# A change to a kernel

A Trainium2 kernel in raw Bass for eight cores. Each change is traced through the code before it is run; then its result is given, and at the end why.

## The inputs

From the reference program:

~~~python
kernel_name = 'mk_prb_d1_jaxref_2048_6b2b9b'
def setup_inputs(seed: int = 0):
    np.random.seed(seed)
    _w = jnp.asarray
    def _L0_attn_setup():
        import jax, jax.numpy as jnp
        import numpy as np
        B, S, DM = (2, 2048, 2048)
        H, KVH, HD = (16, 4, 128)
        REP = H // KVH
        ROPE_BASE = 10000.0
        EPS = 1e-06
        def _rope_tables(seq_len, dim):
            inv_freq = 1.0 / ROPE_BASE ** (jnp.arange(0, dim, 2, dtype=jnp.float32) / dim)
            t = jnp.arange(seq_len, dtype=jnp.float32)
            freqs = jnp.outer(t, inv_freq)
            emb = jnp.concatenate([freqs, freqs], -1)
            return (jnp.cos(emb), jnp.sin(emb))
        def _rotate_half(x):
            d = x.shape[-1] // 2
            return jnp.concatenate([-x[..., d:], x[..., :d]], axis=-1)
        key = jax.random.key(seed)
        k0, k1, k2, k3, k4 = jax.random.split(key, 5)
        w = lambda k, o, i: jax.random.normal(k, (o, i), jnp.float32) * (1.0 / np.sqrt(i))
        return {'x': jax.random.normal(k0, (B, S, DM), jnp.float32), 'Wq': w(k1, H * HD, DM), 'Wk': w(k2, KVH * HD, DM), 'Wv': w(k3, KVH * HD, DM), 'Wo': w(k4, DM, H * HD)}
    _L0_attn_in = _L0_attn_setup()
    def _L0_ffn_setup():
        import jax, jax.numpy as jnp
        import numpy as np
        E = 8
        TOP_K = 2
        H = 2048
        I = 1408
        SI = 5632
        key = jax.random.key(seed)
        ks = jax.random.split(key, 9)
        s = lambda fan_in: 1.0 / np.sqrt(fan_in)
        return {'hidden_states': jax.random.normal(ks[0], (4, 2048, H), dtype=jnp.float32), 'router_w': jax.random.normal(ks[1], (E, H), dtype=jnp.float32) * s(H), 'w_gate': jax.random.normal(ks[2], (E, H, I), dtype=jnp.float32) * s(H), 'w_up': jax.random.normal(ks[3], (E, H, I), dtype=jnp.float32) * s(H), 'w_down': jax.random.normal(ks[4], (E, I, H), dtype=jnp.float32) * s(I), 'sw_gate': jax.random.normal(ks[5], (H, SI), dtype=jnp.float32) * s(H), 'sw_up': jax.random.normal(ks[6], (H, SI), dtype=jnp.float32) * s(H), 'sw_down': jax.random.normal(ks[7], (SI, H), dtype=jnp.float32) * s(SI), 'shared_gate_w': jax.random.normal(ks[8], (H,), dtype=jnp.float32) * s(H)}
    _L0_ffn_in = _L0_ffn_setup()
    _d = {
        "L0_attn_x": _L0_attn_in["x"],
        "L0_attn_Wq": _L0_attn_in["Wq"],
        "L0_attn_Wk": _L0_attn_in["Wk"],
        "L0_attn_Wv": _L0_attn_in["Wv"],
        "L0_attn_Wo": _L0_attn_in["Wo"],
        "L0_ffn_router_w": _L0_ffn_in["router_w"],
        "L0_ffn_w_gate": _L0_ffn_in["w_gate"],
        "L0_ffn_w_up": _L0_ffn_in["w_up"],
        "L0_ffn_w_down": _L0_ffn_in["w_down"],
        "L0_ffn_sw_gate": _L0_ffn_in["sw_gate"],
        "L0_ffn_sw_up": _L0_ffn_in["sw_up"],
        "L0_ffn_sw_down": _L0_ffn_in["sw_down"],
        "L0_ffn_shared_gate_w": _L0_ffn_in["shared_gate_w"],
    }
    _x0 = _d["L0_attn_x"]
    _d["L0_attn_x"] = jax.random.normal(jax.random.fold_in(jax.random.key(seed), 1), (4, 2048, 2048), dtype=_x0.dtype)
    del _x0
    return _d
~~~

## The kernel

This version passes the check below. Parts that the changes do not touch are left out, as marked.

~~~python
import contextlib
import numpy as np
import concourse.bass as bass
import concourse.mybir as mybir
from concourse.bass_utils import run_bass_kernel_spmd
F32 = mybir.dt.float32
BF16 = mybir.dt.bfloat16
I32 = mybir.dt.int32
AF = mybir.ActivationFunctionType
ALU = mybir.AluOpType
AX = mybir.AxisListType
B, S, DM = 4, 2048, 2048
H, KVH, HD = 16, 4, 128
NT = 1024
TCH = NT // 128
ICH = DM // 128
NE, IFF, SI = 8, 1408, 5632
IFCH = IFF // 128
NUNIT = 12
LN_EPS = 1e-5
ATT_EPS = 1e-6
ROPE_BASE = 10000.0
N_PK, N_Q, N_K = 2 * KVH, 2 * H, 2 * KVH
ROPE_LAG = 3
VM = 384
NFULL = 2 * NT // VM
def visit_sizes():
    sizes = [VM] * NFULL
    j = NFULL
    while True:
        worst = max([min(VM - 1, (2 * NT - VM * full) // (j - full + 1))
                     for full in range(NFULL + 1) if 1 <= j - full + 1 <= NE])
        if worst <= 0:
            return sizes
        sizes.append((worst + 7) // 8 * 8)
        j += 1
        if j - NFULL + 1 > NE:
            return sizes
VSIZE = visit_sizes()
NV = len(VSIZE)
VSUB = [(n + 127) // 128 for n in VSIZE]
VROW = [128 * sum(VSUB[:j]) for j in range(NV + 1)]
NSLOT = VROW[NV]
NU = SI // IFF
PIECE = 2048
THIRD = [(0, 4), (4, 8), (8, 11)]
NRING = 11
RATE = 0.325
def make_schedule():
    routed = [("rx", 0, s) for s in range(VSUB[0])]
    for j in range(NV):
        routed += [("rg", j, i) for i in range(IFCH)]
        for ft in range(4):
            routed.append(("rd", j, ft))
            if j + 1 < NV and ft < VSUB[j + 1]:
                routed.append(("rx", j + 1, ft))
    shared = []
    for u in range(NU):
        shared += [("sg", u, i) for i in range(IFCH)] + [("sd", u, ft) for ft in range(4)]
    def cost(step):
        kind, a, _ = step
        if kind == "rx":
            return 2.0, 0.0
        if kind == "rg":
            return 32 * max(VSIZE[a] / 2.25, 60.0) / 1000, 2.1
        if kind == "rd":
            return VSUB[a] * IFCH * 0.228, 2.88
        return (14.6, 2.1) if kind == "sg" else (20.1, 2.88)
    order, took, moved = [], 0.0, 0.0
    ri = si = 0
    while ri < len(routed):
        us, mb = cost(routed[ri])
        if (si and moved + mb <= RATE * 1000 * (took + us) / 1000 + 6.0) or si >= len(shared) - 9:
            order.append(routed[ri])
            ri += 1
        else:
            us, mb = cost(shared[si])
            order.append(shared[si])
            si += 1
        took += us
        moved += mb
    ct = 0
    while si < len(shared):
        if shared[si] == ("sd", NU - 1, 0):
            order += [("cb", c, 0) for c in range(ct, TCH)]
            ct = TCH
        order.append(shared[si])
        si += 1
        for _ in range(2):
            if ct < TCH:
                order.append(("cb", ct, 0))
                ct += 1
    return order
SCHED = make_schedule()
STEP_GROUPS = [{"rx": 2, "rg": 2, "rd": VSUB[a] if k == "rd" else 0, "sg": 4, "sd": 4, "cb": 0}[k] for k, a, _ in SCHED]
STEP_PIECES = [{"rx": 0, "rg": 2, "rd": 3, "sg": 2, "sd": 3, "cb": 0}[k] for k, _, _ in SCHED]
GROUP0 = [sum(STEP_GROUPS[:n]) for n in range(len(SCHED) + 1)]
PIECE0 = [sum(STEP_PIECES[:n]) for n in range(len(SCHED) + 1)]
PIECE_READ = []
for _n, (_k, _a, _b) in enumerate(SCHED):
    _g = GROUP0[_n]
    if _k == "rg":
# ... lines 103 to 105 left out
    elif _k in ("rd", "sd"):
        PIECE_READ += [GROUP0[_n + 1]] * 3
LAST_ROUTED = max(n for n, s in enumerate(SCHED) if s[0] == "rd")
C_E8, C_LT, C_CE7, C_JV, C_RW, C_EI, C_CT = 0, 8, 72, 80, 80 + NV, 80 + 2 * NV, 88 + 2 * NV
N_CONST = 88 + 2 * NV + 34
def build_program():
    nc = bass.Bass("TRN2", target_bir_lowering=False, dynamic_dma_scratch_size=4096)
    d_x = nc.dram_tensor("x_main", [NT, DM], F32, kind="ExternalInput")
    d_xp = nc.dram_tensor("x_prefix", [NT, DM], F32, kind="ExternalInput")
    d_wq = nc.dram_tensor("wq_oc", [H * 128, DM], F32, kind="ExternalInput")
    d_wk = nc.dram_tensor("wk_oc", [KVH * 128, DM], F32, kind="ExternalInput")
    d_wv = nc.dram_tensor("wv_p", [128, ICH * 512], F32, kind="ExternalInput")
    d_wo = nc.dram_tensor("wo_fq", [4 * 128, 16 * 512], F32, kind="ExternalInput")
    d_rtT = nc.dram_tensor("rtT", [128, ICH * NE], F32, kind="ExternalInput")
    d_wgu = nc.dram_tensor("w_gate_up", [NE * IFCH * 2 * 128, PIECE], F32, kind="ExternalInput")
    d_wda = nc.dram_tensor("w_down_a", [NE * 4 * 2 * 128, PIECE], F32, kind="ExternalInput")
    d_wdb = nc.dram_tensor("w_down_b", [NE * 4 * 128, 1536], F32, kind="ExternalInput")
    d_swgu = nc.dram_tensor("sw_gate_up", [NU * IFCH * 2 * 128, PIECE], F32, kind="ExternalInput")
    d_swda = nc.dram_tensor("sw_down_a", [NU * 4 * 2 * 128, PIECE], F32, kind="ExternalInput")
    d_swdb = nc.dram_tensor("sw_down_b", [NU * 4 * 128, 1536], F32, kind="ExternalInput")
    d_sgT = nc.dram_tensor("sgT", [128, ICH], F32, kind="ExternalInput")
    d_cos = nc.dram_tensor("cosT", [128, NT], F32, kind="ExternalInput")
    d_sin = nc.dram_tensor("sinT", [128, NT], F32, kind="ExternalInput")
    d_cosp = nc.dram_tensor("cosTp", [128, NT], F32, kind="ExternalInput")
    d_sinp = nc.dram_tensor("sinTp", [128, NT], F32, kind="ExternalInput")
    d_mask = nc.dram_tensor("maskJI", [128, 128], F32, kind="ExternalInput")
    d_id32 = nc.dram_tensor("id32", [128, 128], F32, kind="ExternalInput")
    d_rmat = nc.dram_tensor("rmat", [128, 128], F32, kind="ExternalInput")
    d_tri = nc.dram_tensor("tri", [128, 128], F32, kind="ExternalInput")
    d_const = nc.dram_tensor("route_const", [128, N_CONST], F32, kind="ExternalInput")
    d_pmask = nc.dram_tensor("pmask", [128, 1], F32, kind="ExternalInput")
    d_out = nc.dram_tensor("out", [NT, DM], F32, kind="ExternalOutput")
    d_xn = nc.dram_tensor("xn_rows", [NT, DM], BF16, kind="Internal")
    d_xg = nc.dram_tensor("x_slots", [NSLOT, DM], BF16, kind="Internal")
    d_y = nc.dram_tensor("y_slots", [NSLOT, DM], F32, kind="Internal")
    OA = nc.alloc_sbuf_tensor("OA", [128, TCH * DM], F32)
    XN = nc.alloc_sbuf_tensor("XN", [128, ICH * NT], BF16)
    A1 = nc.alloc_sbuf_tensor("A1", [128, 16 * NT], BF16)
    KV = nc.alloc_sbuf_tensor("KV", [128, KVH * NT + TCH * KVH * 129], BF16)
    KV32 = KV.bitcast(F32)
    KTOK = nc.alloc_sbuf_tensor("KTOK", [128, KVH * 128], BF16)
    STS = nc.alloc_sbuf_tensor("STS", [128, KVH * 129], BF16)
    STS32 = nc.alloc_sbuf_tensor("STS32", [128, KVH * 129], F32)
    U = nc.alloc_sbuf_tensor("U", [128, 5632], F32)
    UB = U.bitcast(BF16)
    U32I = U.bitcast(I32)
    WA = nc.alloc_sbuf_tensor("WA", [128, 12288], BF16)
    WA32 = WA.bitcast(F32)
    GS = nc.alloc_sbuf_tensor("GS", [128, 2 * 512], F32)
    GSB = GS.bitcast(BF16)
    MASK = nc.alloc_sbuf_tensor("MASK", [128, 128], F32)
    ID32 = nc.alloc_sbuf_tensor("ID32", [128, 128], F32)
    IDB = nc.alloc_sbuf_tensor("IDB", [128, 128], BF16)
    RMAT = nc.alloc_sbuf_tensor("RMAT", [128, 128], BF16)
    PMASK = nc.alloc_sbuf_tensor("PMASK", [128, 1], F32)
    RT32 = nc.alloc_sbuf_tensor("RT32", [128, ICH * NE], F32)
    SGT = nc.alloc_sbuf_tensor("SGT", [128, ICH], BF16)
    YST = nc.alloc_sbuf_tensor("YST", [128, 4 * 512], F32)
    YSTB = YST.bitcast(BF16)
    GSR = nc.alloc_sbuf_tensor("GSR", [128, 2 * VM], F32)
    TRI = nc.alloc_sbuf_tensor("TRI", [128, 128], BF16)
    ONES = nc.alloc_sbuf_tensor("ONES", [128, 128], BF16)
    RC = nc.alloc_sbuf_tensor("RC", [128, N_CONST], F32)
    MSK = nc.alloc_sbuf_tensor("MSK", [128, TCH * NE], BF16)
    SLOT = nc.alloc_sbuf_tensor("SLOT", [128, 2 * TCH], I32)
    SIG = nc.alloc_sbuf_tensor("SIG", [128, TCH], F32)
    AM = nc.alloc_sbuf_tensor("AM", [128, 2 * 128], BF16)
    STAT = nc.alloc_sbuf_tensor("STAT", [128, 16 * 8], F32)
    T2 = nc.alloc_sbuf_tensor("T2", [128, 32], F32)
    DEN = nc.alloc_sbuf_tensor("DEN", [128, 16], F32)
    LG = nc.alloc_sbuf_tensor("LG", [128, TCH * NE], F32)
    TOP = nc.alloc_sbuf_tensor("TOP", [128, 256], F32)
    TRASH = nc.alloc_sbuf_tensor("TRASH", [128, 2048], BF16)
    CSB = TRASH
    PS = [nc.alloc_psum_tensor("ps%d" % i, [128, 512], F32) for i in range(7)]
    PT = nc.alloc_psum_tensor("pt", [128, 1024], BF16)
    def oa(ct, lo=0, hi=DM):
        return OA[:, ct * DM + lo:ct * DM + hi]
    def xslot(k):
        return WA32[:, (k % 3) * 2048:(k % 3 + 1) * 2048]
    def uslot(k, lo=0, hi=2048):
        return U[:, (k % 2) * 2048 + lo:(k % 2) * 2048 + hi]
    def lnT(t, ct, q):
        return bass.AP(t, (q * 4) * NT + ct * 128, [[t.shape[1], 128], [NT, 4], [1, 128]])
    A1_32 = A1.bitcast(F32)
    def kf(lo, hi):
        return KV[:, lo:hi]
    def vt(lo, hi):
        return KV[:, KVH * NT + lo:KVH * NT + hi]
    HR0 = IFCH * NT
    IDX0 = 5120
    def piece(n, width=PIECE):
        k = n % NRING
        return UB[:, k * PIECE:k * PIECE + width] if k < 5 else WA[:, (k - 5) * PIECE:(k - 5) * PIECE + width]
    def xrow(n):
        return TRASH[:, :] if n % 2 == 0 else KV[:, 6144:8192]
    STG = UB[:, 8192:10240]
    def yrow(k):
        return KV32[:, 0:2048] if k == 0 else A1_32[:, HR0 // 2:HR0 // 2 + 2048]
    def rope_item(n):
        if n < N_PK:
            oc, tt, t, kind = n // 2, n % 2, KV, "pk"
        elif n < N_PK + N_Q:
            oc, tt, t, kind = (n - N_PK) // 2, n % 2, A1, "q"
        else:
            oc, tt, t, kind = (n - N_PK - N_Q) // 2, n % 2, KV, "k"
        return kind, oc, tt, t[:, oc * NT + tt * 512:oc * NT + tt * 512 + 512]
    def head(h, c):
        return A1[:, h * NT + c * 128:h * NT + c * 128 + 128]
    def g3(t, col):
        return bass.AP(t, col, [[t.shape[1], 128], [NE, TCH], [1, NE]])
    def gbc(t, col):
        return bass.AP(t, col, [[t.shape[1], 128], [1, TCH], [0, NE]])
    def ev_v(qc, main, q):
        return 6 * qc + (3 + q if main else 1 + q // 2)
    def ev_a(qc, main, q):
        return 6 * qc + (3 + q if main else 1 + q // 2)
    def bc(t, col, s1, n1, s2, n2):
        return bass.AP(t, col, [[t.shape[1], 128], [s1, n1], [s2, n2]])
    NUM_BANK = [1, 4, 2, 3]
    RBANK = [0, 1, 4]
    PAIRS = [[2, 3], [5, 6]]
    st = contextlib.ExitStack()
    with st:
        def sem(name):
            return st.enter_context(nc.semaphore(name))
# ... lines 232 to 234 left out
        s_init = sem("state_zeroed")
# ... lines 236 to 249 left out
        s_ktp, s_ktev = sem("k_transposed"), sem("k_tok_evicted")
        s_smm, s_sacc = sem("state_mm"), sem("state_added")
        s_stcp = sem("state_copied")
# ... lines 253 to 262 left out
        s_piece = [sem("piece%d_loaded" % i) for i in range(NRING)]
        s_grp = sem("ffn_groups_mm")
        s_sil, s_h, s_dev = sem("silu_done"), sem("h_done"), sem("down_added")
        s_xrow = [sem("x_row%d_loaded" % i) for i in range(2)]
        s_xe, s_rsil, s_rh, s_yev = sem("x_evicted"), sem("r_silu_done"), sem("r_h_done"), sem("y_evicted")
        s_yst = [sem("y_store%d_done" % i) for i in range(4)]
        s_yg, s_cb = [sem("y_gather%d_done" % i) for i in range(2)], sem("combined")
        s_out = sem("stored")
        WO_IN = []
        for c in range(1, TCH, 2):
            for fq in (0, 1):
                for ct in (c - 1, c):
                    WO_IN.append((fq, ct))
        def prog_tensor(t):
# ... lines 277 to 308 left out
            def project(n, w_no, src):
                _, oc, tt, _ = rope_item(n)
                base = (w_no % 2) * 2048
                t.wait_ge(s_pw[w_no % 2], 16 * (w_no // 2 + 1))
                if n >= 4:
                    t.wait_ge(s_pev, n - 3)
                for ic in range(ICH):
                    ins = t.matmul(PS[n % 4][:, :], WA[:, base + ic * 128:base + (ic + 1) * 128],
                                   src[:, ic * NT + tt * 512:ic * NT + tt * 512 + 512],
                                   start=(ic == 0), stop=(ic == ICH - 1))
                ins.then_inc(s_pmm, 1)
            def rotate(n):
                t.wait_ge(s_pev, n + 1)
                if n >= 2:
                    t.wait_ge(s_rotev, n - 1)
                t.matmul(PS[4 + n % 2][:, :], RMAT[:, :], rope_item(n)[3],
                         start=True, stop=True).then_inc(s_rot, 1)
            def v_project(first, src):
                t.wait_ge(s_vw, 16)
                for ct in range(TCH):
                    if ct >= 2:
                        t.wait_ge(s_vev, first + ct - 1)
                    for ic in range(ICH):
                        ins = t.matmul(PS[ct % 2][:, :], src[:, ic * NT + ct * 128:ic * NT + ct * 128 + 128],
                                       WA[:, 4096 + ic * 512:4096 + (ic + 1) * 512],
                                       start=(ic == 0), stop=(ic == ICH - 1))
                    ins.then_inc(s_vmm, 1)
            def state(k, c):
                for g in range(KVH):
                    ins = t.transpose(PT[:, g * 128:(g + 1) * 128], kf(g * NT + c * 128, g * NT + c * 128 + 128),
                                      IDB[:, :])
                ins.then_inc(s_ktp, 1)
                t.wait_ge(s_ktev, k + 1)
                for g in range(KVH):
                    if k:
                        t.wait_ge(s_sacc, 4 * (k - 1) + g + 1)
                    t.matmul(PS[NUM_BANK[g]][:, 0:129], KTOK[:, g * 128:(g + 1) * 128],
                             vt(c * KVH * 129 + g * 129, c * KVH * 129 + (g + 1) * 129),
                             start=True, stop=True).then_inc(s_smm, 1)
# ... lines 348 to 360 left out
            for c in range(TCH):
                if c:
                    t.wait_ge(s_ktev, c)
                state(c, c)
            t.wait_ge(s_sacc, 4 * TCH)
# ... lines 366 to 388 left out
            def wo_in(w):
                fq, ct = WO_IN[w]
                t.wait_ge(s_wow[fq], 64)
                t.wait_ge(s_fev_v, ct + 1)
                t.wait_ge(s_fev_a, ct + 1)
                if w:
                    t.wait_ge(s_woev, w)
                wt = UB if fq == 0 else WA
                for cc in range(16):
                    ins = t.matmul(PS[5][:, :], head(cc, ct), wt[:, cc * 512:(cc + 1) * 512],
                                   start=(cc == 0), stop=(cc == 15))
                ins.then_inc(s_wo, 1)
# ... lines 401 to 403 left out
            def scores(c, h):
                n = c * H + h
                if n >= 2:
                    t.wait_ge(s_am, n - 1)
                t.matmul(PS[0 if h % 2 == 0 else 6][:, 0:128],
                         kf((h // KVH) * NT + c * 128, (h // KVH) * NT + c * 128 + 128),
                         head(h, c), start=True, stop=True).then_inc(s_ab, 1)
# ... lines 411 to 460 left out
            def loaded(n):
                t.wait_ge(s_piece[n % NRING], 16 * (n // NRING + 1))
            def routed_x(xs, sub, n):
                t.wait_ge(s_xrow[xs % 2], 16 * (xs // 2 + 1))
                for hh in range(2):
                    if xs or hh:
                        t.wait_ge(s_xe, 2 * xs + hh)
                    for k in range(8):
                        ic = hh * 8 + k
                        ins = t.transpose(PT[:, k * 128:(k + 1) * 128], xrow(xs)[:, ic * 128:(ic + 1) * 128],
                                          IDB[:, :])
                    ins.then_inc(s_grp, 1)
            def routed_gate_up(j, i, n, p):
                k, nt = j * IFCH + i, VSIZE[j]
                if i == 0:
                    t.wait_ge(s_xe, 2 * sum(VSUB[:j + 1]))
                    if j:
                        t.wait_ge(s_yev, 4 * sum(VSUB[:j]))
                loaded(p)
                if k >= 2:
# ... lines 481 to 494 left out
            def routed_down(j, ft, n, p):
                t.wait_ge(s_rh, IFCH * (j + 1))
                for k in range(3):
                    loaded(p + k)
# ... lines 499 to 525 left out
            def shared_down(u, ft, n, p):
                if ft == 0:
                    t.wait_ge(s_h, 2 * IFCH * (u + 1))
                for k in range(3):
                    loaded(p + k)
# ... lines 531 to 554 left out
                elif kind == "sd":
                    shared_down(a, b, n, p)
        def prog_vector(v):
            v.memset(bass.AP(KV, KVH * NT + 128, [[KV.shape[1], 128], [129, TCH * KVH], [1, 1]]), 1.0)
            v.memset(ONES[:, :], 1.0)
            v.memset(YST[:, :], 0.0).then_inc(s_zt, 1)
            v.memset(STS32[:, :], 0.0).then_inc(s_init, 1)
            def variance(idx):
                s0 = idx * 8
                v.tensor_scalar(STAT[:, s0 + 2:s0 + 3], STAT[:, s0:s0 + 1], 1.0 / DM, None, ALU.mult)
                v.tensor_scalar(STAT[:, s0 + 4:s0 + 5], STAT[:, s0 + 1:s0 + 2], 1.0 / DM, None, ALU.mult)
                v.drain()
                v.tensor_tensor(STAT[:, s0 + 3:s0 + 4], STAT[:, s0 + 2:s0 + 3], STAT[:, s0 + 2:s0 + 3], ALU.mult)
                v.drain()
                v.tensor_tensor(STAT[:, s0 + 4:s0 + 5], STAT[:, s0 + 4:s0 + 5], STAT[:, s0 + 3:s0 + 4], ALU.subtract)
                v.drain()
                v.tensor_scalar(STAT[:, s0 + 4:s0 + 5], STAT[:, s0 + 4:s0 + 5], LN_EPS, None,
                                ALU.add).then_inc(s_var, 1)
            def normalize(qc, main):
                s0 = ((TCH if main else 0) + qc) * 8
                v.wait_ge(s_rstd, 2 * qc + main + 1)
                if main and qc:
                    v.wait_ge(s_rmm, qc)
                src = oa(qc) if main else xslot(qc)
                dst = uslot(qc) if main else xslot(qc)
                v.tensor_scalar(dst, src, STAT[:, s0 + 2:s0 + 3], STAT[:, s0 + 6:s0 + 7],
                                ALU.subtract, ALU.mult).then_inc(s_xn, 1)
            for pc in range(TCH + 2):
                if pc >= 2:
                    qc = pc - 2
                    normalize(qc, 0)
                    for q in (0, 2):
                        v.wait_ge(s_tp, 8 * qc + q + 1)
                        v.tensor_copy(lnT(A1, qc, q), PS[q % 2][:, 0:512]).then_inc(s_ev_v, 1)
                    normalize(qc, 1)
                    for q in range(4):
# ... lines 591 to 601 left out
                if pc < TCH:
                    v.wait_ge(s_xm[pc], 16)
                    v.reduce_sum(STAT[:, (TCH + pc) * 8:(TCH + pc) * 8 + 1], oa(pc), axis=AX.X).then_inc(s_sum_v, 1)
                if 1 <= pc <= TCH:
                    v.wait_ge(s_sq, 2 * pc - 1)
# ... lines 607 to 612 left out
            def first_of(eq, eq_col):
                v.tensor_tensor(T1, eq, bc(RC, C_E8, 0, TCH, 1, NE), ALU.mult)
                v.drain()
                v.reduce_max(T2[:, 16:24], g3(TOP, 192), axis=AX.X)
                v.drain()
                v.tensor_tensor(eq, T1, gbc(T2, 16), ALU.is_equal)
                v.drain()
# ... lines 620 to 633 left out
            v.tensor_tensor(MSK[:, :], EQ1, EQ2, ALU.add).then_inc(s_cmb, 1)
            v.tensor_tensor(T2[:, 16:24], T2[:, 8:16], T2[:, 0:8], ALU.subtract).then_inc(s_d2, 1)
            v.wait_ge(s_e2, 1)
            v.tensor_scalar(T2[:, 16:24], T2[:, 24:32], 1.0, None, ALU.add)
# ... lines 638 to 641 left out
            def assign_slots():
                R_N, R_Q, R_QM, R_R, R_B, R_QT, R_RV, R_START = 0, 8, 16, 24, 32, 40, 48, 56
                R_DA, R_DB, R_EV, R_BQ, R_P, R_T, R_S = 64, 72, 80, 96, 112, 192, 320
                def row8(col):
                    return YST[:, col:col + NE]
# ... lines 647 to 714 left out
            def rope(n):
                kind, oc, tt, d = rope_item(n)
                v.wait_ge(s_csm if kind != "pk" else s_csp, 32)
                v.wait_ge(s_pev, n + 1)
                if n:
# ... lines 720 to 726 left out
                v.drain()
                v.tensor_scalar(GSB[:, 512:1024], GSB[:, 0:512], 0.0, None, ALU.min).then_inc(s_rmin, 1)
                v.drain()
                v.tensor_scalar(GSB[:, 0:512], GSB[:, 0:512], 0.0, None, ALU.max)
                v.wait_ge(s_rexp, n + 1)
                v.drain()
                if kind == "pk":
                    v.tensor_tensor(GSB[:, 0:512], GSB[:, 0:512], GSB[:, 512:1024], ALU.add)
                    v.drain()
                    v.tensor_scalar(d, GSB[:, 0:512], PMASK[:, 0:1], None, ALU.mult).then_inc(s_rfin, 1)
                else:
                    v.tensor_tensor(d, GSB[:, 0:512], GSB[:, 512:1024], ALU.add).then_inc(s_rfin, 1)
            def v_evict(first):
                for ct in range(TCH):
                    v.wait_ge(s_vmm, first + ct + 1)
                    v.tensor_copy(bass.AP(KV, KVH * NT + ct * KVH * 129, [[KV.shape[1], 128], [129, KVH], [1, 128]]),
                                  PS[ct % 2][:, :]).then_inc(s_vev, 1)
            def state_add(k):
                for g in range(KVH):
                    v.wait_ge(s_smm, 4 * k + g + 1)
                    v.tensor_tensor(STS32[:, g * 129:(g + 1) * 129], STS32[:, g * 129:(g + 1) * 129],
                                    PS[NUM_BANK[g]][:, 0:129], ALU.add).then_inc(s_sacc, 1)
# ... lines 749 to 758 left out
            def wo_add(w):
                fq, ct = WO_IN[w]
                v.wait_ge(s_wo, w + 1)
                v.tensor_tensor(oa(ct, fq * 512, (fq + 1) * 512), oa(ct, fq * 512, (fq + 1) * 512),
                                PS[5][:, :], ALU.add).then_inc(s_woev, 1)
            def mask(c, h):
                n = c * H + h
                v.wait_ge(s_ab, n + 1)
                if n >= 2:
                    v.wait_ge(s_num, n - 1)
                v.tensor_tensor(AM[:, (h % 2) * 128:(h % 2) * 128 + 128],
                                PS[0 if h % 2 == 0 else 6][:, 0:128], MASK[:, :], ALU.mult).then_inc(s_am, 1)
            for c in range(TCH):
                mask(c, 0)
# ... lines 773 to 789 left out
                v.tensor_copy(bass.AP(A1, c * 128, [[A1.shape[1], 128], [NT, 8], [1, 128]]),
                              PT[:, :]).then_inc(s_fev_v, 1)
            for w in range(12, 16):
                wo_add(w)
# ... lines 794 to 801 left out
            def routed_x(xs, j, sub, g):
                cols = min(128, VSIZE[j] - sub * 128)
                for hh in range(2):
                    v.wait_ge(s_grp, g + hh + 1)
                    v.tensor_copy(bass.AP(KV, hh * 8 * VM + sub * 128, [[KV.shape[1], 128], [VM, 8], [1, cols]]),
                                  bass.AP(PT, 0, [[PT.shape[1], 128], [128, 8], [1, cols]])).then_inc(s_xe, 1)
            def routed_h(j, i, g):
                k, nt = j * IFCH + i, VSIZE[j]
                v.wait_ge(s_rsil, k + 1)
                v.wait_ge(s_grp, g + 2)
                v.tensor_tensor(A1[:, HR0 + i * VM:HR0 + i * VM + nt], GSR[:, (k % 2) * VM:(k % 2) * VM + nt],
                                PS[RBANK[(2 * k + 1) % 3]][:, 0:nt], ALU.mult).then_inc(s_rh, 1)
            def shared_h(u, i, g):
                for tt in range(2):
                    k = 2 * (u * IFCH + i) + tt
                    v.wait_ge(s_sil, k + 1)
                    v.wait_ge(s_grp, g + 2 * tt + 2)
                    v.tensor_tensor(A1[:, i * NT + tt * 512:i * NT + tt * 512 + 512],
                                    GS[:, (k % 2) * 512:(k % 2 + 1) * 512],
                                    PS[PAIRS[k % 2][1]][:, :], ALU.mult).then_inc(s_h, 1)
            def shared_add(u, ft, g):
                for ctg in range(4):
                    q = 4 * (4 * u + ft) + ctg
                    v.wait_ge(s_grp, g + ctg + 1)
                    for k in range(2):
                        ct = 2 * ctg + k
                        o = oa(ct, ft * 512, (ft + 1) * 512)
                        v.scalar_tensor_tensor(o, PS[PAIRS[q % 2][k]][:, :], SIG[:, ct:ct + 1], o,
                                               ALU.mult, ALU.add).then_inc(s_dev, 1)
            def combine(ct):
                for k in range(2):
                    v.wait_ge(s_yg[k], 16 * (ct + 1))
                    v.drain()
                    v.scalar_tensor_tensor(oa(ct), yrow(k), T2[:, 16 + 8 * k + ct:17 + 8 * k + ct], oa(ct),
                                           ALU.mult, ALU.add).then_inc(s_cb, 1)
            xs = 0
            for n, (kind, a, b) in enumerate(SCHED):
                g = GROUP0[n]
                if kind == "rx":
                    routed_x(xs, a, b, g)
# ... lines 842 to 850 left out
        def prog_scalar(s):
            def load_prefix(pc):
                if pc >= 3:
                    s.wait_ge(s_tp, 8 * (pc - 3) + 4)
                s.dma_start(xslot(pc), d_xp[pc * 128:(pc + 1) * 128, :]).then_inc(s_xp[pc % 3], 16)
            def rstd(idx, k):
                s0 = idx * 8
                s.wait_ge(s_var, k + 1)
                s.activation(STAT[:, s0 + 7:s0 + 8], STAT[:, s0 + 4:s0 + 5], AF.Ln)
                s.drain()
                s.activation(STAT[:, s0 + 6:s0 + 7], STAT[:, s0 + 7:s0 + 8], AF.Exp,
                             scale=-0.5).then_inc(s_rstd, 1)
            load_prefix(0)
            load_prefix(1)
            for pc in range(TCH + 2):
                if pc >= 2:
                    qc = pc - 2
                    for q in (1, 3):
                        s.wait_ge(s_tp, 8 * qc + q + 1)
                        s.copy(lnT(A1, qc, q), PS[q % 2][:, 0:512]).then_inc(s_ev_a, 1)
                    for q in range(4):
                        s.wait_ge(s_tp, 8 * qc + 4 + q + 1)
                        if q % 2 == 0:
                            if qc and q == 0:
                                s.wait_ge(s_xd[(qc - 1) % 2], 16 * ((qc + 1) // 2))
                            s.wait_ge(s_ev_v, ev_v(qc, 1, q))
                            s.copy(uslot(qc + 1, q * 512, (q + 1) * 512), PS[q % 2][:, 0:512]).then_inc(s_ev_a, 1)
                        else:
                            s.copy(lnT(XN, qc, q), PS[q % 2][:, 0:512]).then_inc(s_ev_a, 1)
                if 1 <= pc and pc + 1 < TCH:
                    load_prefix(pc + 1)
# ... lines 882 to 897 left out
            s.wait_ge(s_d2, 1)
            s.activation(T2[:, 24:32], T2[:, 16:24], AF.Exp).then_inc(s_e2, 1)
            def evict(n):
                s.wait_ge(s_pmm, n + 1)
                s.copy(rope_item(n)[3], PS[n % 4][:, :]).then_inc(s_pev, 1)
            def rope(n):
                s.wait_ge(s_rot, n + 1)
                if n:
                    s.wait_ge(s_sin, n)
                s.copy(GSB[:, 1024:1536], PS[4 + n % 2][:, :]).then_inc(s_rotev, 1)
                s.wait_ge(s_rmin, n + 1)
                s.activation(GSB[:, 512:1024], GSB[:, 512:1024], AF.Exp).then_inc(s_rexp, 1)
            def project(lo, hi):
                for n in range(lo, hi):
                    evict(n)
                    if n - lo >= ROPE_LAG:
                        rope(n - ROPE_LAG)
                for n in range(hi - ROPE_LAG, hi):
                    rope(n)
            def k_tok(k):
                s.wait_ge(s_ktp, k + 1)
                if k:
                    s.wait_ge(s_smm, 4 * k)
                s.copy(KTOK[:, :], PT[:, 0:KVH * 128]).then_inc(s_ktev, 1)
            project(0, N_PK)
            for c in range(TCH):
                k_tok(c)
            project(N_PK, N_PK + N_Q)
            project(N_PK + N_Q, N_PK + N_Q + N_K)
            s.wait_ge(s_init, 1)
            for c in range(TCH):
                s.wait_ge(s_sacc, 4 * (TCH + c))
                if c:
                    s.wait_ge(s_num, H * c)
                s.copy(STS[:, :], STS32[:, :]).then_inc(s_stcp, 1)
                for h in range(H):
                    j = h % 4
                    if j == 0:
                        s.wait_ge(s_den, c * 4 + h // 4 + 1)
                    s.activation(head(h, c), PS[NUM_BANK[j]][:, 0:128], AF.Copy,
                                 scale=DEN[:, 4 + j:5 + j]).then_inc(s_oev, 1)
                k_tok(TCH + c)
                s.wait_ge(s_flip, 2 * c + 2)
                s.copy(bass.AP(A1, 8 * NT + c * 128, [[A1.shape[1], 128], [NT, 8], [1, 128]]),
                       PT[:, :]).then_inc(s_fev_a, 1)
            for ct in range(TCH):
                s.wait_ge(s_gmm, ct + 1)
                s.activation(SIG[:, ct:ct + 1], PS[4][:, 0:1], AF.Sigmoid).then_inc(s_sig, 1)
            def routed_silu(j, i, g):
                k, nt = j * IFCH + i, VSIZE[j]
                s.wait_ge(s_grp, g + 1)
                if k >= 2:
                    s.wait_ge(s_rh, k - 1)
                s.activation(GSR[:, (k % 2) * VM:(k % 2) * VM + nt], PS[RBANK[(2 * k) % 3]][:, 0:nt],
                             AF.Silu).then_inc(s_rsil, 1)
            def shared_silu(u, i, g):
                for tt in range(2):
                    k = 2 * (u * IFCH + i) + tt
                    s.wait_ge(s_grp, g + 2 * tt + 1)
                    if k >= 2:
                        s.wait_ge(s_h, k - 1)
                    s.activation(GS[:, (k % 2) * 512:(k % 2 + 1) * 512], PS[PAIRS[k % 2][0]][:, :],
                                 AF.Silu).then_inc(s_sil, 1)
            def routed_y(j, ft, g):
                for sub in range(VSUB[j]):
                    dq = 4 * sum(VSUB[:j]) + ft * VSUB[j] + sub
                    s.wait_ge(s_grp, g + sub + 1)
                    if dq >= 4:
                        s.wait_ge(s_yst[dq % 4], 16 * (dq // 4))
                    s.copy(YST[:, (dq % 4) * 512:(dq % 4 + 1) * 512], PS[RBANK[dq % 3]][:, :]).then_inc(s_yev, 1)
            for n, (kind, a, b) in enumerate(SCHED):
                g = GROUP0[n]
# ... lines 970 to 975 left out
        def prog_gpsimd(g):
            g.dma_start(IDB[:, :], d_id32.ap()).then_inc(s_cbf, 16)
            g.dma_start(RMAT[:, :], d_rmat.ap()).then_inc(s_cbf, 16)
            g.dma_start(SGT[:, :], d_sgT.ap()).then_inc(s_cbf, 16)
            g.dma_start(TRI[:, :], d_tri.ap()).then_inc(s_cbf, 16)
            def store_rows(qc):
                g.wait_ge(s_xn, 2 * qc + 2)
                g.dma_start(d_xn[qc * 128:(qc + 1) * 128, :], uslot(qc)).then_inc(s_xd[qc % 2], 16)
            def load_proj(w_no, src, oc):
                base = (w_no % 2) * 2048
                if w_no >= 2:
                    g.wait_ge(s_pmm, 2 * (w_no - 1))
                g.dma_start(WA[:, base:base + 2048], src[oc * 128:(oc + 1) * 128, :]).then_inc(s_pw[w_no % 2], 16)
            for qc in range(5):
                store_rows(qc)
            g.wait_ge(s_sq, 2 * TCH)
            g.dma_start(CSB[:, 0:NT], d_cosp.ap()).then_inc(s_csp, 16)
            g.dma_start(CSB[:, NT:2 * NT], d_sinp.ap()).then_inc(s_csp, 16)
            for qc in range(5, TCH - 1):
                store_rows(qc)
            g.wait_ge(s_tp, 8 * (TCH - 1) + 4)
            for oc in range(2):
                load_proj(oc, d_wk, oc)
            g.dma_start(WA[:, 4096:4096 + ICH * 512], d_wv.ap()).then_inc(s_vw, 16)
            store_rows(TCH - 1)
            for oc in range(2, KVH):
                load_proj(oc, d_wk, oc)
            g.wait_ge(s_rfin, N_PK)
            g.dma_start(CSB[:, 0:NT], d_cos.ap()).then_inc(s_csm, 16)
            g.dma_start(CSB[:, NT:2 * NT], d_sin.ap()).then_inc(s_csm, 16)
            def scatter_rows(ct):
                g.wait_ge(s_stg, 16 * (ct + 1))
                for k in range(2):
                    g.indirect_dma_start(
                        d_xg.ap(), bass.IndirectOffsetOnAxis(ap=SLOT[:, 8 * k + ct:8 * k + ct + 1], axis=0),
                        STG, None).then_inc(s_scat, 16)
            for oc in range(H):
                load_proj(KVH + oc, d_wq, oc)
# ... lines 1014 to 1020 left out
            def load_wo(fq):
                wt = UB if fq % 2 == 0 else WA
                for qq in range(4):
                    g.dma_start(wt[:, qq * 2048:(qq + 1) * 2048],
                                d_wo[fq * 128:(fq + 1) * 128, qq * 2048:(qq + 1) * 2048]).then_inc(s_wow[fq % 2], 16)
# ... lines 1026 to 1032 left out
            def slot_free(n):
                if n >= NRING:
                    g.wait_ge(s_grp, PIECE_READ[n - NRING])
                else:
                    g.wait_ge(s_wo, 20 if n < 5 else 24)
            def gather_piece(n, src, j, c, width=PIECE):
                slot_free(n)
                col = IDX0 + j * 34 + c
                g.indirect_dma_start(piece(n, width), None, src.ap(),
                                     bass.IndirectOffsetOnAxis(ap=U32I[:, col:col + 1], axis=0)
                                     ).then_inc(s_piece[n % NRING], 16)
            def load_piece(n, src, row, width=PIECE):
                slot_free(n)
                g.dma_start(piece(n, width), src[row * 128:(row + 1) * 128, :]).then_inc(s_piece[n % NRING], 16)
            def gather_y(ct):
                if ct == 0:
                    g.wait_ge(s_grp, GROUP0[LAST_ROUTED + 1])
                    for k in range(4):
                        g.wait_ge(s_yst[k], 16 * ((4 * sum(VSUB) - k + 3) // 4))
                for k in range(2):
                    if ct:
                        g.wait_ge(s_cb, 2 * (ct - 1) + k + 1)
                    g.indirect_dma_start(yrow(k), None, d_y.ap(),
                                         bass.IndirectOffsetOnAxis(ap=SLOT[:, 8 * k + ct:8 * k + ct + 1], axis=0)
                                         ).then_inc(s_yg[k], 16)
            for n, (kind, a, b) in enumerate(SCHED):
                p = PIECE0[n]
                if kind == "rg":
                    gather_piece(p, d_wgu, a, 2 * b)
                    gather_piece(p + 1, d_wgu, a, 2 * b + 1)
                elif kind == "rd":
# ... lines 1064 to 1067 left out
                    load_piece(p, d_swgu, (a * IFCH + b) * 2)
                    load_piece(p + 1, d_swgu, (a * IFCH + b) * 2 + 1)
                elif kind == "sd":
                    load_piece(p, d_swda, (a * 4 + b) * 2)
                    load_piece(p + 1, d_swda, (a * 4 + b) * 2 + 1)
                    load_piece(p + 2, d_swdb, a * 4 + b, 1536)
                elif kind == "cb":
                    gather_y(a)
        def prog_sync(sy):
            sy.dma_start(MASK[:, :], d_mask.ap()).then_inc(s_c32, 16)
            sy.dma_start(ID32[:, :], d_id32.ap()).then_inc(s_c32, 16)
            sy.dma_start(PMASK[:, :], d_pmask.ap()).then_inc(s_c32, 16)
            sy.dma_start(RT32[:, :], d_rtT.ap()).then_inc(s_c32, 16)
            sy.dma_start(RC[:, :], d_const.ap()).then_inc(s_c32, 16)
            for ct in range(TCH):
                sy.dma_start(oa(ct), d_x[ct * 128:(ct + 1) * 128, :]).then_inc(s_xm[ct], 16)
            sy.wait_ge(s_zt, 1)
            sy.dma_start(d_xg.ap().rearrange("(k p) f -> p k f", p=128),
                         bass.AP(YSTB, 0, [[YSTB.shape[1], 128], [0, NSLOT // 128], [1, DM]])).then_inc(s_zero, 16)
            for k in range(2):
                sy.wait_ge(s_xd[k], 16 * TCH // 2)
            sy.wait_ge(s_rmm, TCH)
            for ct in range(TCH):
                if ct:
                    sy.wait_ge(s_scat, 32 * ct)
                sy.dma_start(STG, d_xn[ct * 128:(ct + 1) * 128, :]).then_inc(s_stg, 16)
            X_ROW = [VROW[j] + 128 * k for j in range(NV) for k in range(VSUB[j])]
            def load_x(xs):
                sy.dma_start(xrow(xs), d_xg[X_ROW[xs]:X_ROW[xs] + 128, :]).then_inc(s_xrow[xs % 2], 16)
            def store_y(j, ft):
                for sub in range(VSUB[j]):
                    dq = 4 * sum(VSUB[:j]) + ft * VSUB[j] + sub
                    row = VROW[j] + 128 * sub
                    sy.wait_ge(s_yev, dq + 1)
                    sy.dma_start(d_y[row:row + 128, ft * 512:(ft + 1) * 512],
                                 YST[:, (dq % 4) * 512:(dq % 4 + 1) * 512]).then_inc(s_yst[dq % 4], 16)
            def store_out(ft):
                for ct in range(TCH):
                    if ft == 0:
                        sy.wait_ge(s_cb, 2 * ct + 2)
                    sy.wait_ge(s_dev, 8 * (4 * (NU - 1) + ft) + ct + 1)
                    sy.dma_start(d_out[ct * 128:(ct + 1) * 128, ft * 512:(ft + 1) * 512],
                                 oa(ct, ft * 512, (ft + 1) * 512)).then_inc(s_out, 16)
            sy.wait_ge(s_scat, 32 * TCH)
            sy.wait_ge(s_rfin, N_PK + N_Q + N_K)
            load_x(0)
            sy.wait_ge(s_sacc, 8 * TCH)
            sy.wait_ge(s_num, H * TCH)
            load_x(1)
            xs = 0
            for n, (kind, a, b) in enumerate(SCHED):
                if kind == "rx":
                    if xs + 2 < len(X_ROW):
                        sy.wait_ge(s_grp, GROUP0[n] + 2)
                        load_x(xs + 2)
                    xs += 1
                elif kind == "rd":
                    store_y(a, b)
                elif kind == "sd" and a == NU - 1:
                    store_out(b)
            sy.wait_ge(s_out, 16 * 4 * TCH)
# ... lines 1129 to 1136 left out
def _get_nc():
    if "nc" not in _cached:
        _cached["nc"] = build_program()
    return _cached["nc"]
def _rope_tables():
    inv_freq = 1.0 / ROPE_BASE ** (np.arange(0, HD, 2, dtype=np.float32) / HD)
    t = np.arange(S, dtype=np.float32)
    freqs = np.outer(t, inv_freq).astype(np.float32)
    emb = np.concatenate([freqs, freqs], -1)
    return np.cos(emb).astype(np.float32), np.sin(emb).astype(np.float32)
def make_in_maps(inputs):
# ... lines 1148 to 1159 left out
    sg = np.asarray(inputs["L0_ffn_shared_gate_w"], dtype=np.float32)
# ... lines 1161 to 1164 left out
    def gate_up(gate, up):
        both = np.stack([gate, up], axis=1)
        n = both.shape[0]
        both = both.reshape(n, 2, ICH, 128, IFCH, 128).transpose(0, 4, 1, 3, 2, 5)
        return np.ascontiguousarray(both).reshape(n * IFCH * 2 * 128, PIECE)
    def down(w):
        n = w.shape[0]
        w = w.reshape(n, IFCH, 128, 4, 512)
        first = np.ascontiguousarray(w[:, 0:8].reshape(n, 2, 4, 128, 4, 512).transpose(0, 4, 1, 3, 2, 5))
        rest = np.ascontiguousarray(w[:, 8:11].transpose(0, 3, 2, 1, 4))
        return first.reshape(n * 4 * 2 * 128, PIECE), rest.reshape(n * 4 * 128, 1536)
# ... lines 1176 to 1197 left out
    route_const = np.concatenate([np.tile(route_row, (128, 1)), j[:, None] + piece_rows[None, :]],
# ... lines 1199 to 1218 left out
def kernel(**inputs):
    nc = _get_nc()
    in_maps = make_in_maps(inputs)
    res = run_bass_kernel_spmd(nc, in_maps, core_ids=list(range(8)))
    out = np.empty((B, S, DM), dtype=np.float32)
    for core in range(8):
        b = core // 2
        hh = core % 2
        out[b, hh * NT:(hh + 1) * NT, :] = res.results[core]["out"]
    return out
~~~

## The check

Each version is built for the chip and then run in the instruction-level simulator with its race detector on. The run must end, and the outputs must be finite and agree with the reference within bounds. A version can fail by a data race, a semaphore race, a deadlock, NaN or inf, wrong values, a read of memory that it has not written, or a refusal by the build. The simulator fills memory that was never written with NaN and refuses most reads of bytes that still belong to an earlier tile.

## Change 1, to the kernel above

~~~diff
--- before.py
+++ after.py
@@ -22,7 +22,7 @@
 ROPE_BASE = 10000.0
 N_PK, N_Q, N_K = 2 * KVH, 2 * H, 2 * KVH
 ROPE_LAG = 3
-VM = 384
+VM = 512
 NFULL = 2 * NT // VM
 def visit_sizes():
     sizes = [VM] * NFULL
@@ -46,6 +46,8 @@
 THIRD = [(0, 4), (4, 8), (8, 11)]
 NRING = 11
 RATE = 0.325
+AHEAD = 8.0
+TAIL = 13
 def make_schedule():
     routed = [("rx", 0, s) for s in range(VSUB[0])]
     for j in range(NV):
@@ -68,32 +70,31 @@
         return (14.6, 2.1) if kind == "sg" else (20.1, 2.88)
     order, took, moved = [], 0.0, 0.0
     ri = si = 0
+    after_down = False
     while ri < len(routed):
         us, mb = cost(routed[ri])
-        if (si and moved + mb <= RATE * 1000 * (took + us) / 1000 + 6.0) or si >= len(shared) - 9:
-            order.append(routed[ri])
-            ri += 1
-        else:
+        late = moved + mb > RATE * 1000 * (took + us) / 1000 + AHEAD
+        if si < len(shared) - TAIL and (si == 0 or late or (after_down and routed[ri][0] != "rx")):
             us, mb = cost(shared[si])
             order.append(shared[si])
             si += 1
+            after_down = False
+        else:
+            after_down = routed[ri][0] == "rd" or (after_down and routed[ri][0] == "rx")
+            order.append(routed[ri])
+            ri += 1
         took += us
         moved += mb
-    ct = 0
-    while si < len(shared):
-        if shared[si] == ("sd", NU - 1, 0):
-            order += [("cb", c, 0) for c in range(ct, TCH)]
-            ct = TCH
-        order.append(shared[si])
-        si += 1
-        for _ in range(2):
-            if ct < TCH:
-                order.append(("cb", ct, 0))
-                ct += 1
+    for n, step in enumerate(shared[si:]):
+        order.append(step)
+        if n >= 4 and n % 2 == 0 and n - 4 < TCH:
+            order += [("cg", n - 4, 0), ("cg", n - 3, 0)]
+        if n >= 2 and n % 2 == 0 and n - 2 < TCH:
+            order += [("cb", n - 2, 0), ("cb", n - 1, 0)]
     return order
 SCHED = make_schedule()
-STEP_GROUPS = [{"rx": 2, "rg": 2, "rd": VSUB[a] if k == "rd" else 0, "sg": 4, "sd": 4, "cb": 0}[k] for k, a, _ in SCHED]
-STEP_PIECES = [{"rx": 0, "rg": 2, "rd": 3, "sg": 2, "sd": 3, "cb": 0}[k] for k, _, _ in SCHED]
+STEP_GROUPS = [{"rx": 2, "rg": 2, "rd": VSUB[a] if k == "rd" else 0, "sg": 4, "sd": 4, "cg": 0, "cb": 0}[k] for k, a, _ in SCHED]
+STEP_PIECES = [{"rx": 0, "rg": 2, "rd": 3, "sg": 2, "sd": 3, "cg": 0, "cb": 0}[k] for k, _, _ in SCHED]
 GROUP0 = [sum(STEP_GROUPS[:n]) for n in range(len(SCHED) + 1)]
 PIECE0 = [sum(STEP_PIECES[:n]) for n in range(len(SCHED) + 1)]
 PIECE_READ = []
@@ -109,7 +110,7 @@
 C_E8, C_LT, C_CE7, C_JV, C_RW, C_EI, C_CT = 0, 8, 72, 80, 80 + NV, 80 + 2 * NV, 88 + 2 * NV
 N_CONST = 88 + 2 * NV + 34
 def build_program():
-    nc = bass.Bass("TRN2", target_bir_lowering=False, dynamic_dma_scratch_size=4096)
+    nc = bass.Bass("TRN2", target_bir_lowering=False, dynamic_dma_scratch_size=2048)
     d_x = nc.dram_tensor("x_main", [NT, DM], F32, kind="ExternalInput")
     d_xp = nc.dram_tensor("x_prefix", [NT, DM], F32, kind="ExternalInput")
     d_wq = nc.dram_tensor("wq_oc", [H * 128, DM], F32, kind="ExternalInput")
@@ -140,12 +141,12 @@
     d_y = nc.dram_tensor("y_slots", [NSLOT, DM], F32, kind="Internal")
     OA = nc.alloc_sbuf_tensor("OA", [128, TCH * DM], F32)
     XN = nc.alloc_sbuf_tensor("XN", [128, ICH * NT], BF16)
-    A1 = nc.alloc_sbuf_tensor("A1", [128, 16 * NT], BF16)
+    A1 = nc.alloc_sbuf_tensor("A1", [128, IFCH * NT + IFCH * VM], BF16)
     KV = nc.alloc_sbuf_tensor("KV", [128, KVH * NT + TCH * KVH * 129], BF16)
     KV32 = KV.bitcast(F32)
-    KTOK = nc.alloc_sbuf_tensor("KTOK", [128, KVH * 128], BF16)
-    STS = nc.alloc_sbuf_tensor("STS", [128, KVH * 129], BF16)
-    STS32 = nc.alloc_sbuf_tensor("STS32", [128, KVH * 129], F32)
+    ST = nc.alloc_sbuf_tensor("ST", [128, KVH * 128 + 3 * KVH * 129], BF16)
+    KTOK, STS = ST[:, 0:KVH * 128], ST[:, KVH * 128:KVH * 257]
+    STS32 = ST.bitcast(F32)[:, KVH * 257 // 2:KVH * 257 // 2 + KVH * 129]
     U = nc.alloc_sbuf_tensor("U", [128, 5632], F32)
     UB = U.bitcast(BF16)
     U32I = U.bitcast(I32)
@@ -198,10 +199,10 @@
         k = n % NRING
         return UB[:, k * PIECE:k * PIECE + width] if k < 5 else WA[:, (k - 5) * PIECE:(k - 5) * PIECE + width]
     def xrow(n):
-        return TRASH[:, :] if n % 2 == 0 else KV[:, 6144:8192]
+        return TRASH[:, :] if n % 2 == 0 else ST[:, 0:2048]
     STG = UB[:, 8192:10240]
     def yrow(k):
-        return KV32[:, 0:2048] if k == 0 else A1_32[:, HR0 // 2:HR0 // 2 + 2048]
+        return (KV32[:, 0:2048], KV32[:, 2048:4096], A1_32[:, HR0 // 2:HR0 // 2 + 2048], YST[:, :])[k]
     def rope_item(n):
         if n < N_PK:
             oc, tt, t, kind = n // 2, n % 2, KV, "pk"
@@ -266,7 +267,7 @@
         s_xrow = [sem("x_row%d_loaded" % i) for i in range(2)]
         s_xe, s_rsil, s_rh, s_yev = sem("x_evicted"), sem("r_silu_done"), sem("r_h_done"), sem("y_evicted")
         s_yst = [sem("y_store%d_done" % i) for i in range(4)]
-        s_yg, s_cb = [sem("y_gather%d_done" % i) for i in range(2)], sem("combined")
+        s_yg, s_cb = [sem("y_gather%d_done" % i) for i in range(4)], sem("combined")
         s_out = sem("stored")
         WO_IN = []
         for c in range(1, TCH, 2):
@@ -558,7 +559,7 @@
             v.memset(bass.AP(KV, KVH * NT + 128, [[KV.shape[1], 128], [129, TCH * KVH], [1, 1]]), 1.0)
             v.memset(ONES[:, :], 1.0)
             v.memset(YST[:, :], 0.0).then_inc(s_zt, 1)
-            v.memset(STS32[:, :], 0.0).then_inc(s_init, 1)
+            v.memset(STS32, 0.0).then_inc(s_init, 1)
             def variance(idx):
                 s0 = idx * 8
                 v.tensor_scalar(STAT[:, s0 + 2:s0 + 3], STAT[:, s0:s0 + 1], 1.0 / DM, None, ALU.mult)
@@ -830,9 +831,10 @@
                                                ALU.mult, ALU.add).then_inc(s_dev, 1)
             def combine(ct):
                 for k in range(2):
-                    v.wait_ge(s_yg[k], 16 * (ct + 1))
+                    b = 2 * (ct % 2) + k
+                    v.wait_ge(s_yg[b], 16 * (ct // 2 + 1))
                     v.drain()
-                    v.scalar_tensor_tensor(oa(ct), yrow(k), T2[:, 16 + 8 * k + ct:17 + 8 * k + ct], oa(ct),
+                    v.scalar_tensor_tensor(oa(ct), yrow(b), T2[:, 16 + 8 * k + ct:17 + 8 * k + ct], oa(ct),
                                            ALU.mult, ALU.add).then_inc(s_cb, 1)
             xs = 0
             for n, (kind, a, b) in enumerate(SCHED):
@@ -918,7 +920,7 @@
                 s.wait_ge(s_ktp, k + 1)
                 if k:
                     s.wait_ge(s_smm, 4 * k)
-                s.copy(KTOK[:, :], PT[:, 0:KVH * 128]).then_inc(s_ktev, 1)
+                s.copy(KTOK, PT[:, 0:KVH * 128]).then_inc(s_ktev, 1)
             project(0, N_PK)
             for c in range(TCH):
                 k_tok(c)
@@ -929,7 +931,7 @@
                 s.wait_ge(s_sacc, 4 * (TCH + c))
                 if c:
                     s.wait_ge(s_num, H * c)
-                s.copy(STS[:, :], STS32[:, :]).then_inc(s_stcp, 1)
+                s.copy(STS, STS32).then_inc(s_stcp, 1)
                 for h in range(H):
                     j = h % 4
                     if j == 0:
@@ -1049,12 +1051,12 @@
                     g.wait_ge(s_grp, GROUP0[LAST_ROUTED + 1])
                     for k in range(4):
                         g.wait_ge(s_yst[k], 16 * ((4 * sum(VSUB) - k + 3) // 4))
+                if ct >= 2:
+                    g.wait_ge(s_cb, 2 * (ct - 1))
                 for k in range(2):
-                    if ct:
-                        g.wait_ge(s_cb, 2 * (ct - 1) + k + 1)
-                    g.indirect_dma_start(yrow(k), None, d_y.ap(),
+                    g.indirect_dma_start(yrow(2 * (ct % 2) + k), None, d_y.ap(),
                                          bass.IndirectOffsetOnAxis(ap=SLOT[:, 8 * k + ct:8 * k + ct + 1], axis=0)
-                                         ).then_inc(s_yg[k], 16)
+                                         ).then_inc(s_yg[2 * (ct % 2) + k], 16)
             for n, (kind, a, b) in enumerate(SCHED):
                 p = PIECE0[n]
                 if kind == "rg":
@@ -1071,7 +1073,7 @@
                     load_piece(p, d_swda, (a * 4 + b) * 2)
                     load_piece(p + 1, d_swda, (a * 4 + b) * 2 + 1)
                     load_piece(p + 2, d_swdb, a * 4 + b, 1536)
-                elif kind == "cb":
+                elif kind == "cg":
                     gather_y(a)
         def prog_sync(sy):
             sy.dma_start(MASK[:, :], d_mask.ap()).then_inc(s_c32, 16)
~~~

### Trace

1. The diff in order:
- `VM` goes 384 to 512: visit sizes, `NV`, `NSLOT`, and the strides in KV, A1 and GSR.
- `make_schedule` gets `AHEAD`, `TAIL` and `after_down`; the tail emits `cg` and `cb` steps; the step tables gain `cg`.
- DMA scratch goes 4096 to 2048.
- A1 becomes `IFCH * NT + IFCH * VM` wide.
- KTOK, STS and STS32 become views of one tensor `ST`.
- `xrow(1)` moves from KV to `ST[:, 0:2048]`.
- `yrow` has four buffers: two in KV, one in A1, and YST. `s_yg` has four semaphores, and `combine` and `gather_y` are re-indexed.

2. Visit sizes. `NFULL` = 4.
- j=4: 2048//5 = 409, rounded to 416. j=5: 341 to 344. j=6: 292 to 296. j=7: 256.
- j=8 (full=1): 192. j=9: 128. j=10: 64. j=11: worst 0, so return.
- `NV` = 11 and `VSUB` = 4,4,4,4,4,3,3,2,2,1,1, sum 32, so `NSLOT` = 4096.
- Index columns reach 5120 + 11·34 = 5494, under 5632. `N_CONST` = 144. YST scratch offsets such as `R_P` and `R_T` were used with `NV` = 13, and `NV` shrinks. The bodies of `assign_slots` and `make_in_maps` are left out.

3. Does a 512-wide visit fit?
- PSUM: 512 fp32 is exactly 2 KiB, and the Trainium skill's PSUM page limits a matmul output to one bank of that size. The moving width of 512 is also legal.
- KV: the last element is 8·512 + 7·512 + 512 = 8192, and KV has 4096 + 4128 = 8224 columns.
- A1: 11264 + 10·512 + 512 = 16896, its exact width. Visit 0 is full, so it writes the new columns before any shorter visit.
- GSR: 2·512. `rx` steps hang on `ft < VSUB[j + 1]` with ft 0..3, enough for four subs.

4. SBUF in bytes.
- OA 65536, XN 32768, A1 33792, KV 16448, ST 4120, U 22528, WA 24576, GS 4096 make 203864.
- MASK to SGT adds 2084, YST 8192, GSR 4096, TRI/ONES/RC 1088, MSK to TRASH 6816: 226140.
- Scratch 2048 brings 228188, against 229376.
- The version before: A1 and GSR each 1024 less, RC 16 more, scratch 4096, so 228204. The new sum is 16 bytes lower, and three tensors became one, so padding cannot grow. Space closes.
- Whether a 2048-byte ring suffices for a 128-row indirect DMA is not settled by the Trainium skill in numbers; the largest DMA shapes on the GpSimd queue are unchanged.

5. The `ST` views. KTOK is 0:512 and STS 512:1028. STS32 starts at fp32 column 514, bf16 column 1028, and ends at 1030, the tensor's end of 2060 bf16. No overlap. The printed uses slice an AP again, `KTOK[:, g * 128:(g + 1) * 128]`, as `xrow(xs)[:, ...]` already does.

6. Can `load_x(1)` overwrite live state in `ST`? It waits `s_sacc` ≥ 64 and `s_num` ≥ 128.
- `state_add` runs for k = 0..15, four increments each: 64 is the last STS32 write, and each add follows the matmul that read KTOK.
- STS is read by the numerator matmuls; `s.wait_ge(s_num, H * c)` already protects STS by that count, and 128 is all of them. The last STS32-to-STS copy precedes the last 16 of them. Those two waits close it.

7. KV now takes x data over 6144:8192, former V storage. V's readers are TensorE matmuls; the copy waits `s_grp` from transposes issued later on TensorE, whose matmuls the skill says start and complete in program order. Ordered. Later visits overwrite KV only after `rx` transposes that follow the gate/up groups.

8. The schedule. `shared` has 60 steps; the loop stops taking them at 47, so the tail holds at least 13. Each trip advances `ri` or `si`, so it ends. A 13-step tail is nine `sg` (n=0..8) and four `sd` (n=9..12).
- At n=2, `cb` 0 and 1 are appended, yet `cg` 0 and 1 come only at n=4. Does the combine wait for ever?
- VectorE stops after step 2 on `s_yg[0]`. GpSimd has its own queue: it must load the pieces of steps 3 and 4 first. Step 4's last piece is P0+9; minus 11 is P0-2, a piece of the `rd` at step -1. Its groups need TensorE and ScalarE, not a later vector step. So GpSimd reaches `cg` 0.
- `cg` 0 also waits `GROUP0[LAST_ROUTED + 1]`, the step just before the tail, and each `s_yst` slot at 16·32 of its 32 stores (4·32 = 128 over four). Scalar and sync deliver these independently.

9. Middle and last trips.
- `cg` 4 (n=8) waits `s_cb` ≥ 6, that is ct 0..2; `cb` 2 sits after n=4. Its pieces go back to step 3.
- `cg` 6 comes after `sd` at n=10. Piece P9+5-11 = P9-6 is the gate piece of step 6, while VectorE is blocked after step 8. `s_cb` ≥ 10 means ct 0..4, done after n=6; `cg` 7 needs 12, ct 5, also done.
- A longer tail has at most six pieces of lead, still below 11. No cycle.

10. Gather buffers. ct=0 uses KV32 0:2048 and 2048:4096; ct=1 uses A1 bf16 11264:15360 and YST.
- KV and the A1 part are last read by routed matmuls, covered by the `s_grp` wait. YST's stores are covered by the four `s_yst` waits, which ct=1 inherits in GpSimd's issue order.
- ct=2 waits `s_cb` ≥ 2, both combines of ct 0; ct=3 waits 4. Each `s_yg[b]` has one DMA in flight and reaches 16·(ct//2+1), so no mixed increments.
- `combine` keeps `v.drain()` before each accumulate into `oa(ct)`.

11. `store_out(0)` waits `s_cb` ≥ 2·ct+2, and all `cb` fall by n=8, before the last `sd` steps on VectorE, so later columns are covered through `s_dev`. The removed `s_cb` wait per k is replaced by the per-pair one. The vector, scalar and tensor dispatch chains are partly unseen; the visible kinds are tested by name.

12. Weighing: no fault follows from printed lines. The riskiest new access is the gather into YST and A1, closed by the `s_grp` and four `s_yst` waits at ct 0. The early `cb` is resolved by GpSimd running ahead. Residual doubt is the halved scratch and the unseen slot code. A pass is forecast.

Verdict before the run: it passes the check (chance of passing: 81 in 100).

### Result

The version passed the check.

## Why change 1 passed

A near version deadlocked:

~~~text
DeadlockException: Deadlock detected!
simulate(): machine quiescent with 5 timeline(s) still parked — deadlock:
  Core 0: DVE waits for ACT, ACT waits for PE, PE waits for PL, PL waits for DVE.
  Core 0: DVE is stuck at I-18062 (EventSemaphore, just before kernel.py:822): silu_done (Sem182) is 66 and must be >= 67. ACT I-20025 (Activation, kernel.py:963) would add 1, but comes 2 instructions after I-20023, where ACT is stuck; 21 more instructions would add to it.
[cut]
~~~

From that version to this one:

~~~diff
--- before.py
+++ after.py
@@ -86,13 +86,11 @@
         took += us
         moved += mb
-    for ct in range(TCH + 2):
-        if ct < TCH:
-            order.append(("cg", ct, 0))
-        if ct >= 1:
-            order.append(shared[si])
-            si += 1
-        if ct >= 2:
-            order.append(("cb", ct - 2, 0))
-    return order + shared[si:]
+    for n, step in enumerate(shared[si:]):
+        order.append(step)
+        if n >= 4 and n % 2 == 0 and n - 4 < TCH:
+            order += [("cg", n - 4, 0), ("cg", n - 3, 0)]
+        if n >= 2 and n % 2 == 0 and n - 2 < TCH:
+            order += [("cb", n - 2, 0), ("cb", n - 1, 0)]
+    return order
 SCHED = make_schedule()
 STEP_GROUPS = [{"rx": 2, "rg": 2, "rd": VSUB[a] if k == "rd" else 0, "sg": 4, "sd": 4, "cg": 0, "cb": 0}[k] for k, a, _ in SCHED]
~~~

The change could most easily have broken in the order of `cg` and `cb` steps. GpSimd runs `gather_y` in its own queue, and the same queue loads the weight pieces. For `ct >= 2` it stops at `g.wait_ge(s_cb, 2 * (ct - 1))`, so the combines it needs must not sit behind shared work whose pieces GpSimd has still to load.

The near version emitted `cg 0, cg 1, shared step, cg 2, shared step, cb 0`. There `cg 2` waits for `s_cb >= 2`, both adds of `cb 0`. VectorE reaches `cb 0` only after the second shared step, and that step's pieces are queued behind `cg 2`. The message shows this ring: DVE waits for ACT, ACT for PE, PE for PL, PL for DVE. `silu_done` at 66 with 67 needed is the first wait of gate step 33, `("sg", 3, 0)`, likely that second shared step.

This version issues `cb 0` and `cb 1` after tail step 2, and `cg 2` only after step 6. GpSimd needs nothing from VectorE beyond step 2 to reach `cg 0`, and later waits lag likewise: `cg 4` needs 6, and `cb 2` stands after step 4. The rule, that a queue runs in program order, is read from the code and agrees with the message.

On a chip. No chip run of this version is shown, and a pass in the simulator leaves that open.

The trace in hindsight. The forecast was right. Steps 8 and 9 decided it: they asked whether `cb` before `cg` stalls and followed both queues. Their counts assume the shortest tail. Step 9's "`cg` 6 comes after `sd` at n=10" holds for 13 steps; the near run's 66, with the schedule loop unchanged, points to a likely tail of 16 (one `sd`, eleven `sg`, four `sd`), so n=10 is an `sg` and its last piece, P0+22, goes back to P0+11, step 5's gate piece. Likewise step 8's last piece becomes P0+10, reaching P0-1, still that `rd`. No cycle either way. The byte sum of 228188 recounts. Step 6 rested on the left-out lines that raise `s_num`. The pass settles, in the simulator, the halved scratch and the unseen slot code.

To carry over. When a schedule interleaves gathers with weight loads on one queue, check that each gather's wait on a consumer is met by work whose own loads stand earlier in that queue.
